# A change to a kernel

A Trainium2 kernel in raw Bass. Each change is traced through the code before it is run; then its result is given, and at the end why.

## The reference

~~~python
import numpy as np
import jax
import jax.numpy as jnp
def _softmax(x, axis=-1):
    return jax.nn.softmax(x, axis=axis)
def _gelu(x):
    return jax.nn.gelu(x, approximate=True)
def _silu(x):
    return jax.nn.silu(x)
def _sigmoid(x):
    return jax.nn.sigmoid(x)
def _layernorm(x, axis=-1, eps=1e-05):
    m = jnp.mean(x, axis=axis, keepdims=True)
    v = jnp.var(x, axis=axis, keepdims=True)
    return (x - m) / jnp.sqrt(v + eps)
def _scatter_add(tgt, idx, src, axis=0):
    return tgt.at[idx].add(src)
def _segment_sum(src, seg, n):
    return jax.ops.segment_sum(src, seg, n)
kernel_name = 'mk_macaron_d1_jaxref_r4_942f94'
def setup_inputs(seed: int=0):
    np.random.seed(seed)
    _w = jnp.asarray
    def _L0_attn_setup():
        import jax, jax.numpy as jnp
        import numpy as np
        D = 256
        M = 16
        H = D // M
        EPS = 1e-05
        def _rmsnorm(x, w, eps=EPS):
            var = jnp.mean(jnp.square(x), axis=-1, keepdims=True)
            return x * jax.lax.rsqrt(var + eps) * w
        key = jax.random.key(seed)
        ks = jax.random.split(key, 5)
        B, T = (4, 256)
        x = jax.random.normal(ks[0], (B, T, D), dtype=jnp.float32)
        norm_w = jnp.ones((D,), dtype=jnp.float32)
        s = 1.0 / np.sqrt(D)
        W_v = jax.random.uniform(ks[1], (D, D), dtype=jnp.float32, minval=-s, maxval=s)
        W_a = jax.random.uniform(ks[2], (H * M * (M + 1), D), dtype=jnp.float32, minval=-s, maxval=s)
        W_out = jax.random.uniform(ks[3], (D, D), dtype=jnp.float32, minval=-s, maxval=s)
        return {'x': x, 'norm_w': norm_w, 'W_v': W_v, 'W_a': W_a, 'W_out': W_out}
    _L0_attn_in = _L0_attn_setup()
    def _L0_ffn_setup():
        import jax, jax.numpy as jnp
        import numpy as np
        D, H, E, K, S = (256, 512, 8, 2, 1)
        B, L = (4, 512)
        key = jax.random.key(seed)
        ks = jax.random.split(key, 9)
        std = 0.02
        return {'x': jax.random.normal(ks[0], (B, L, D), dtype=jnp.float32), 'router_w': jax.random.normal(ks[1], (E, D), dtype=jnp.float32) * std, 'experts_bias': jnp.zeros((E,), dtype=jnp.float32), 'w1': jax.random.normal(ks[2], (E, D, H), dtype=jnp.float32) * std, 'w3': jax.random.normal(ks[3], (E, D, H), dtype=jnp.float32) * std, 'w2': jax.random.normal(ks[4], (E, H, D), dtype=jnp.float32) * std, 'sw1': jax.random.normal(ks[5], (S, D, H), dtype=jnp.float32) * std, 'sw3': jax.random.normal(ks[6], (S, D, H), dtype=jnp.float32) * std, 'sw2': jax.random.normal(ks[7], (S, H, D), dtype=jnp.float32) * std}
    _L0_ffn_in = _L0_ffn_setup()
    _d = {'L0_attn_x': _L0_attn_in['x'], 'L0_attn_norm_w': _L0_attn_in['norm_w'], 'L0_attn_W_v': _L0_attn_in['W_v'], 'L0_attn_W_a': _L0_attn_in['W_a'], 'L0_attn_W_out': _L0_attn_in['W_out'], 'L0_ffn_router_w': _L0_ffn_in['router_w'], 'L0_ffn_experts_bias': _L0_ffn_in['experts_bias'], 'L0_ffn_w1': _L0_ffn_in['w1'], 'L0_ffn_w3': _L0_ffn_in['w3'], 'L0_ffn_w2': _L0_ffn_in['w2'], 'L0_ffn_sw1': _L0_ffn_in['sw1'], 'L0_ffn_sw3': _L0_ffn_in['sw3'], 'L0_ffn_sw2': _L0_ffn_in['sw2']}
    _x0 = _d['L0_attn_x']
    _d['L0_attn_x'] = jax.random.normal(jax.random.fold_in(jax.random.key(seed), 1), (8, 512, 256), dtype=_x0.dtype)
    del _x0
    return _d
def reference(L0_attn_x, L0_attn_norm_w, L0_attn_W_v, L0_attn_W_a, L0_attn_W_out, L0_ffn_router_w, L0_ffn_experts_bias, L0_ffn_w1, L0_ffn_w3, L0_ffn_w2, L0_ffn_sw1, L0_ffn_sw3, L0_ffn_sw2):
    def _L0_attn_ref(x, norm_w, W_v, W_a, W_out):
        import jax, jax.numpy as jnp
        import numpy as np
        D = 256
        M = 16
        H = D // M
        EPS = 1e-05
        def _rmsnorm(x, w, eps=EPS):
            var = jnp.mean(jnp.square(x), axis=-1, keepdims=True)
            return x * jax.lax.rsqrt(var + eps) * w
        B, T, _ = x.shape
        h = _rmsnorm(x, norm_w)
        v = (h @ W_v.T).reshape(B, T, H, M)
        gate_logits = (h @ W_a.T).reshape(B, T, H, M, M + 1)
        gates = jax.nn.softmax(gate_logits, axis=-1)
        a0 = gates[..., 0]
        A = gates[..., 1:]
        A_t = jnp.moveaxis(A, 1, 0)
        u_t = jnp.moveaxis(a0 * v, 1, 0)
        def step(state, inp):
            At, ut = inp
            new = jnp.einsum('bhij,bhj->bhi', At, state) + ut
            return (new, new)
        init = jnp.zeros((B, H, M), dtype=x.dtype)
        _, ys = jax.lax.scan(step, init, (A_t, u_t))
        h_out = jnp.moveaxis(ys, 0, 1).reshape(B, T, D)
        return x + h_out @ W_out.T
    def _L0_ffn_ref(x, router_w, experts_bias, w1, w3, w2, sw1, sw3, sw2):
        import jax, jax.numpy as jnp
        import numpy as np
        D, H, E, K, S = (256, 512, 8, 2, 1)
        B, L = (4, 512)
        b, l, d = x.shape
        xf = x.reshape(-1, d)
        sg = jnp.einsum('td,sdh->tsh', xf, sw1)
        su = jnp.einsum('td,sdh->tsh', xf, sw3)
        shared_out = jnp.einsum('tsh,shd->td', jax.nn.silu(sg) * su, sw2)
        logits = xf @ router_w.T + experts_bias
        rw, sel = jax.lax.top_k(logits, K)
        rw = jax.nn.softmax(rw.astype(jnp.float32), axis=-1).astype(x.dtype)
        cw = (jax.nn.one_hot(sel, E, dtype=x.dtype) * rw[..., None]).sum(axis=1)
        g = jnp.einsum('td,edh->teh', xf, w1)
        u = jnp.einsum('td,edh->teh', xf, w3)
        eo = jax.nn.silu(g) * u
        moe_out = jnp.einsum('te,teh,ehd->td', cw, eo, w2)
        return (moe_out + shared_out).reshape(b, l, d)
    x = L0_attn_x
    x = x + 0.5 * _L0_ffn_ref(_layernorm(x, axis=-1), L0_ffn_router_w, L0_ffn_experts_bias, L0_ffn_w1, L0_ffn_w3, L0_ffn_w2, L0_ffn_sw1, L0_ffn_sw3, L0_ffn_sw2)
    x = x + _L0_attn_ref(_layernorm(x, axis=-1), L0_attn_norm_w, L0_attn_W_v, L0_attn_W_a, L0_attn_W_out)
    x = x + 0.5 * _L0_ffn_ref(_layernorm(x, axis=-1), L0_ffn_router_w, L0_ffn_experts_bias, L0_ffn_w1, L0_ffn_w3, L0_ffn_w2, L0_ffn_sw1, L0_ffn_sw3, L0_ffn_sw2)
    return x
_drawn_inputs = setup_inputs
def setup_inputs(seed=0):
    import zlib
    import numpy as np
    out = dict(_drawn_inputs(seed))
    spreads = {'L0_attn_norm_w': (1.0, 0.6), 'L0_ffn_experts_bias': (0.0, 0.8)}
    factors = {'L0_attn_W_v': 3.719,
     'L0_attn_W_a': 7.025,
     'L0_attn_W_out': 3.529,
     'L0_ffn_router_w': 5.204,
     'L0_ffn_w1': 4.477,
     'L0_ffn_w3': 4.433,
     'L0_ffn_w2': 4.428,
     'L0_ffn_sw1': 3.185,
     'L0_ffn_sw3': 3.133,
     'L0_ffn_sw2': 3.151}
    for name, (base, spread) in spreads.items():
        noise = np.random.default_rng([zlib.crc32(name.encode()), seed]).standard_normal(out[name].shape)
        drawn = base * np.exp(spread * noise) if base else spread * noise
        out[name] = jnp.asarray(drawn.astype(out[name].dtype))
    for name, factor in factors.items():
        out[name] = (out[name] * factor).astype(out[name].dtype)
    return out
~~~

## The kernel

This version passes the check below. Parts that the changes do not touch are left out, as marked.

~~~python
from contextlib import ExitStack
import concourse.bass as bass
from concourse import mybir
F32 = mybir.dt.float32
F16 = mybir.dt.float16
I32 = mybir.dt.int32
U32 = mybir.dt.uint32
ALU = mybir.AluOpType
ACT = mybir.ActivationFunctionType
AX = mybir.AxisListType
P = 128
BATCH, TIME, D = 8, 512, 256
STEPS = P // BATCH
TILES = TIME // STEPS
KD = D // P
HID = 512
HC = HID // P
NE = 8
ITEM = 256
SHARED = BATCH * TIME // ITEM
SPARSE = 2 * BATCH * TIME // ITEM + NE - 1
HEADS, M = 16, 16
GATE = M * (M + 1)
ROW = GATE + M
WS = 64.0
AS = 4.0
EPS = 1e-5
WEXP = 2 * (2 * KD * HID + HC * D)
O1H, O1L = 0, KD * HID
# ... lines 30 to 43 stand in the diff
        w = base + o_hi
        last = dve.scalar_tensor_tensor(out=g.wf[:, w + PART:w + 2 * PART], in0=raw[:, n * PART:(n + 1) * PART],
                                        scalar=WS, in1=g.wf[:, w:w + PART], op0=ALU.mult, op1=ALU.subtract)
    return last
# ... lines 48 to 56 left out
def load_inputs(nc, g, a):
    with ExitStack() as ctx:
        sem = lambda n: ctx.enter_context(nc.semaphore(n))
        x_in, small_in, iotas, tri, ident_z, consts, shared_in, shared_hi = map(sem, (
            "x_in", "small_in", "iotas", "tri", "ident_z", "consts", "shared_in", "shared_hi"))
        block = ctx.enter_context(nc.Block())
        @block.sync
        def _(sp):
# ... lines 65 to 72 left out
            sp.wait_ge(x_in, 16 * BATCH)
        @block.gpsimd
        def _(pool):
# ... lines 76 to 78 left out
                                   a["router_w"][:, k * P:(k + 1) * P].rearrange("e p -> p e")).then_inc(small_in, 16)
                pool.dma_start(g.nw, a["norm_w"].rearrange("(k p) -> p k", p=P)).then_inc(small_in, 16)
            pool.dma_start(g.bias, a["bias"].partition_broadcast(P)).then_inc(small_in, 16)
# ... lines 82 to 98 stand in the diff
            act.activation(g.rw[:, 0], g.rw_raw, ACT.Copy, scale=WS).then_inc(consts, 1)
            act.wait_ge(shared_in, 48)
            split_weights_high(act, g, NE * WEXP, staged(g, NE), ALL_PARTS).then_inc(shared_hi, 1)
        @block.vector
        def _(dve):
# ... lines 104 to 113 stand in the diff
def tile_statistics(g, dve, t, stat):
    dve.bn_stats(g.stats[:, bass.ds(t * 6, 6)], g.x2[:, bass.ds(t * D, D)]).then_inc(stat, 1)
def mean_and_variance(g, dve, stat):
    dve.wait_ge(stat, TILES)
    for t in range(TILES):
        last = dve.bn_aggr(g.mv3[:, t], g.stats[:, t * 6:(t + 1) * 6])
    last.then_inc(stat, 1)
    dve.wait_ge(stat, TILES + 1)
def refined_rsqrt(dve, out, root, value, eps, tmp, then):
    then(dve.reciprocal(out, root))
    then(dve.tensor_tensor(tmp, out, out, ALU.mult))
    then(dve.scalar_tensor_tensor(out=tmp, in0=value, scalar=eps, in1=tmp, op0=ALU.add, op1=ALU.mult))
    then(dve.tensor_scalar(tmp, tmp, -0.5, 1.5, ALU.mult, ALU.add))
# ... lines 127 to 132 stand in the diff
        w = g.work
        rows = [w[:, r * 512:(r + 1) * 512] for r in range(2)]
# ... lines 135 to 137 left out
        yst = [g.late[:, 8192 + r * 512:8704 + r * 512] for r in range(2)]
        gat = [g.late[:, r * D:(r + 1) * D] for r in range(GATHERS)]
        spare = [[w, 0, 1024], [g.late, 8192, 9472], [w, 3072, 4096]]
        def temp(n):
            for s in spare:
                if s[1] + n <= s[2]:
                    s[1] += n
                    return s[0][:, s[1] - n:s[1]]
            raise ValueError("no room")
# ... lines 147 to 149 left out
        member = temp(128).bitcast(F16)
        cum, slot_of, prod = temp(256), temp(256), temp(256)
# ... lines 152 to 158 stand in the diff
        gp, up_, yp = (g.psum[:, 0:2], g.psum[:, 2:4], g.psum[:, 4:6])
        tp, rp = g.psum[:, 6], g.psum[:, 7]
        tbank = [b.bitcast(F16).rearrange("p (l k t) -> p l k t", l=2, k=KD) for b in (tp, g.psum[:, 4])]
        router_ps = rp[:, 0:256]
# ... lines 163 to 177 stand in the diff
            stored = sem("stored")
# ... lines 179 to 198 stand in the diff
            def transposes(src, bank, done):
                for l in range(2):
                    for k in range(KD):
                        for s in range(2):
                            last = pe.transpose(bank[:, l, k, s * P:(s + 1) * P], src((s * 2 + l) * D + k * P), g.ident16)
                last.then_inc(done, 1)
            def token_rows(n):
# ... lines 206 to 211 left out
            def router(n, par):
                pe.wait_ge(r_xt, n + 1)
                for s in range(2):
                    col = n * 2 * NE + s * NE
                    i = 0
                    for k in range(KD):
                        for lx, lw in ((0, 0), (0, 1), (1, 0)):
                            last = pe.matmul(router_ps[:, bass.ds(col, NE)], xt[par][:, lx, k, s * P:(s + 1) * P],
# ... lines 220 to 230 left out
            router(SHARED - 1, 1)
            def ranks():
# ... lines 233 to 244 stand in the diff
                m = 2 * gi + h
                if h == 0:
                    pe.wait_ge(xt_ok, gi + 1)
                if not (isinstance(gi, int) and gi == 0):
                    pe.wait_ge(hid_ok, m - 1)
                for ps, o_hi, o_lo in ((gp, O1H, O1L), (up_, O3H, O3L)):
                    for c in range(2):
                        i = 0
                        for k in range(KD):
                            for lx, o in ((0, o_hi), (0, o_lo), (1, o_hi)):
                                off = o + k * HID + (2 * h + c) * P
                                last = pe.matmul(ps[:, h, c * ITEM:(c + 1) * ITEM], g.wf[:, bass.ds(wbase + off, P)],
# ... lines 257 to 259 left out
            def down(gi, par, h, wbase):
                m = 2 * gi + h
                pe.wait_ge(h_lo, m + 1)
                i = 0
                for c in range(2):
                    for lh, o in ((0, O2H), (0, O2L), (1, O2H)):
                        for s in range(2):
                            off = o + (2 * h + c) * D
                            last = pe.matmul(yp[:, par, s * D:(s + 1) * D],
                                             hb[2 * par + h][:, lh, c, s * P:(s + 1) * P],
                                             g.wf[:, bass.ds(wbase + off, D)],
                                             start=(h == 0 and i == 0), stop=(h == 1 and c == 1 and lh == 1),
                                             skip_group_check=True)
                            i += 1
                last.then_inc(dn_done, 1)
            def item(gi, par, wu, wd, rows_next, y_free):
                up(gi, par, 0, wu)
                rows_next()
                if wd is not None:
                    y_free()
                    down(gi - 1, 1 - par, 0, wd)
                up(gi, par, 1, wu)
                if wd is not None:
                    down(gi - 1, 1 - par, 1, wd)
            ws = NE * WEXP
            nothing = lambda: None
            shared_rows(0, 0)
            item(0, 0, ws, None, lambda: shared_rows(1, 1), nothing)
# ... lines 288 to 299 stand in the diff
            def expert(par):
                return pe.snap(reg[par], min_val=0, max_val=NE - 1) * WEXP
            pe.wait_ge(slots_ok, 1)
            if first:
                pe.wait_ge(split_lo, len(in_turn))
            else:
                pe.wait_ge(w_back, 16)
# ... lines 307 to 313 stand in the diff
                    load_expert(n + 1, 1 - par)
                item(gi, par, cur, before, ahead, lambda: pe.wait_ge(y_sh, gi - 2))
# ... lines 316 to 332 stand in the diff
                load_expert(n + 1, 0)
# ... lines 334 to 347 stand in the diff
            act.activation(g.std, g.mv3[:, :, 1], ACT.Sqrt, bias=g.eps, scale=1.0).then_inc(std, 1)
            def router(n, par):
# ... lines 350 to 352 left out
                act.activation(xt[par].rearrange("p l k t -> p (l k t)"), tbank[par].rearrange("p l k t -> p (l k t)"),
                               ACT.Copy).then_inc(r_xt, 1)
# ... lines 355 to 363 left out
            with act.Fori(1, SHARED // 2 - 1) as q:
                router(2 * q, 0)
                row_high(2 * q + 2, 0)
                router(2 * q + 1, 1)
# ... lines 368 to 376 stand in the diff
                    act.wait_ge(g.raw_in[u[1]], 48)
# ... lines 378 to 387 stand in the diff
                    act.wait_ge(up_done, last_up)
                act.activation(xt[par].rearrange("p l k t -> p (l k t)"), tbank[0].rearrange("p l k t -> p (l k t)"),
                               ACT.Copy).then_inc(xt_ok, 1)
            def half(gi, par, h):
                m = 2 * gi + h
                act.wait_ge(up_done, m + 1)
                if not (isinstance(gi, int) and gi == 0):
                    act.wait_ge(h_lo, m - 1)
                act.activation(hid[h], gp[:, h], ACT.Tanh, scale=0.5 / WS).then_inc(tanh_ok, 1)
# ... lines 397 to 402 left out
            def item(gi, par, nxt, y_copy):
                half(gi, par, 0)
                if nxt:
                    x_high(gi + 1, 1 - par, None if isinstance(gi, int) and gi == 0 else 2 * gi)
                hid_high(gi, par, 0)
                half(gi, par, 1)
                hid_high(gi, par, 1)
                y_copy()
            def y_stage(gi, par, n, first):
                act.wait_ge(dn_done, 2 * gi + 2)
                if not first:
                    act.wait_ge(y_out[par], first_free(n))
                act.activation(yst[par], yp[:, par], ACT.Copy).then_inc(y_sp, 1)
            def first_free(nh):
# ... lines 417 to 448 stand in the diff
                with dve.Fori(0, TILES // 8) as q:
                    for n in range(8):
                        tile_statistics(g, dve, 8 * q + n, stat)
                mean_and_variance(g, dve, stat)
            dve.engine_nop().then_inc(var_ok, 1)
            chain = [0]
            def then(ins):
                ins.then_inc(rt, 1)
                chain[0] += 1
                dve.wait_ge(rt, chain[0])
            dve.wait_ge(std, 1)
            refined_rsqrt(dve, g.rstd, g.std, g.mv3[:, :, 1], EPS, g.ms, then)
            def normalise(n, par):
                for s in range(2):
                    t = 2 * n + s
                    last = dve.tensor_scalar(hid[par][:, s * D:(s + 1) * D], g.x2[:, bass.ds(t * D, D)],
# ... lines 465 to 518 left out
            def slots():
# ... lines 520 to 528 left out
            def tiles():
                passed3 = passed.rearrange("p (n e) -> p n e", e=NE)
                then(dve.tensor_tensor(passed3, g.iota[:, NE + SHARED:].unsqueeze(2).broadcast_to((P, SPARSE, NE)),
# ... lines 532 to 542 stand in the diff
                dve.scalar_tensor_tensor(out=hid[h], in0=hid[h], scalar=1.0, in1=gp[:, h], op0=ALU.add, op1=ALU.mult).then_inc(s_ok, 1)
                dve.wait_ge(s_ok, m + 1)
                dve.scalar_tensor_tensor(out=hid[h], in0=hid[h], scalar=AS / (2 * WS * WS), in1=up_[:, h],
                                         op0=ALU.mult, op1=ALU.mult).then_inc(hid_ok, 1)
            def hid_low(gi, par, h):
                m = 2 * gi + h
                dve.wait_ge(h_hi, m + 1)
                dve.tensor_tensor(hb[2 * par + h][:, 1].rearrange("p c t -> p (c t)"), hid[h],
                                  hb[2 * par + h][:, 0].rearrange("p c t -> p (c t)"), ALU.subtract).then_inc(h_lo, 1)
            def add_y(gi, n, par):
                dve.wait_ge(dn_done, 2 * gi + 2)
                xs = g.x2[:, bass.ds(n * 2 * D, 2 * D)]
                dve.scalar_tensor_tensor(out=xs, in0=yp[:, par], scalar=0.5 / (WS * AS), in1=xs,
                                         op0=ALU.mult, op1=ALU.add).then_inc(y_sh, 1)
            def item(gi, par, add, extra=(None, None)):
                half(gi, par, 0)
                hid_low(gi, par, 0)
                if extra[0]:
                    extra[0]()
                half(gi, par, 1)
                hid_low(gi, par, 1)
                if add is not None:
                    add_y(gi - 1, add, 1 - par)
                if extra[1]:
                    extra[1]()
            item(0, 0, None, (best_logits, best_experts))
# ... lines 569 to 633 stand in the diff
                for k in range(2):
                    n = 2 * t + k
                    r = n % GATHERS
                    if n >= GATHERS:
                        pool.wait_ge(added, n - GATHERS + 1)
                    pool.indirect_dma_start(gat[r], None, g.outs,
                                            bass.IndirectOffsetOnAxis(ap=g.slot[:, k * TILES + t:k * TILES + t + 1], axis=0)
# ... lines 641 to 648 stand in the diff
                    load_weight(sp, a, KEPT - 1 - n // 3, n % 3, piece[n % 2], piece_in[n % 2])
# ... lines 650 to 681 stand in the diff
                                     g.x[b * STEPS:(b + 1) * STEPS, r * per_round:(r + 1) * per_round]).then_inc(stored, 16)
                sp.wait_ge(stored, 16 * BATCH * (TILES // per_round))
# ... lines 684 to 688 left out
def attention(nc, g, a):
    with ExitStack() as ctx:
        def sem(n):
            return ctx.enter_context(nc.semaphore(f"att_{n}"))
        w = g.work
        at = [0]
# ... lines 695 to 713 left out
        raw = [over[:, r * 512:(r + 1) * 512] for r in range(4)]
        late = g.late.bitcast(F16)
# ... lines 716 to 728 left out
        raw_in = [sem(f"raw_in{r}") for r in range(4)]
# ... lines 730 to 737 left out
        y_out, y_in = sem("y_out"), sem("y_in")
# ... lines 739 to 977 left out
            def then(ins):
                ins.then_inc(rc, 1)
                chain[0] += 1
                dve.wait_ge(rc, chain[0])
# ... lines 982 to 1085 left out
def build(nc, a, out):
    g = Core()
    with ExitStack() as ctx:
        def sb(name, shape, dt):
            return ctx.enter_context(nc.sbuf_tensor(name, shape, dt))[:]
        g.x2 = sb("x_tokens", [P, TILES * D], F32)
        g.x = g.x2.rearrange("p (n d) -> p n d", d=D)
        g.wf = sb("expert_weights", [P, (NE + 1) * WEXP], F16)
        late_words = 2 * KD * HEADS * GATE // 2 + 2 * KD * D
        g.late = sb("gate_weights", [P, late_words], F32)
        g.xn = g.late[:, 0:TILES * D]
        g.xn16 = g.xn.bitcast(F16)
        g.work_words = 6144
        g.work = sb("work", [P, g.work_words], F32)
# ... lines 1100 to 1102 left out
        g.before = sb("before", [P, P], F16)
        g.rw_raw = sb("router_raw", [P, KD, NE], F32)
        g.rw = sb("router_weights", [P, 2, KD, NE], F16)
        g.nw = sb("norm_weights", [P, KD], F32)
# ... lines 1107 to 1113 stand in the diff
        g.mv3 = g.mv.rearrange("p (t c) -> p t c", c=2)
        g.std, g.rstd, g.rms, g.ms, g.hs, g.xa, g.xb, g.hb = (sb(n, [P, TILES], F32) for n in (
            "std", "rstd", "rms", "ms", "hs", "xa", "xb", "hb"))
        g.cw = sb("expert_shares", [P, 2 * TILES], F32)
        g.slot = sb("slots_of_tokens", [P, 2 * TILES], U32)
# ... lines 1119 to 1131 stand in the diff
        ffn(nc, g, "f1", a, None)
        attention(nc, g, a)
# ... lines 1134 to 1152 left out
~~~

## The check

Each version is built for the chip and then run in the instruction-level simulator with its race detector on. The run must end, and the outputs must be finite and agree with the reference within bounds. A version can fail by a data race, a semaphore race, a deadlock, NaN or inf, wrong values, a read of memory that it has not written, or a refusal by the build. The simulator fills memory that was never written with NaN and refuses most reads of bytes that still belong to an earlier tile.

## Change 1, to the kernel above

~~~diff
--- before.py
+++ after.py
@@ -30,14 +30,29 @@
 O3H, O3L = 2 * KD * HID, 3 * KD * HID
 O2H, O2L = 4 * KD * HID, 4 * KD * HID + HC * D
 KEPT = 2
-EARLY = 12
-GATHERS = 16
+GATHERS = 12
+ROUND = 8
+SLOT_TILES = SPARSE * ITEM // P
+PAIRS = 2 * TILES
+CHUNK = 16
 PART = KD * HID
 class Core:
     pass
 def split_weights_high(act, g, base, raw, parts):
     for n, o_hi in enumerate(parts):
         last = act.activation(g.wf[:, base + o_hi:base + o_hi + PART], raw[:, n * PART:(n + 1) * PART], ACT.Copy, scale=WS)
+    return last
+def scale_weights(act, raw, parts):
+    n = len(parts) * PART
+    return act.activation(raw[:, 0:n], raw[:, 0:n], ACT.Copy, scale=WS)
+def split_scaled(act, pool, g, base, raw, parts, high):
+    for n, o_hi in enumerate(parts):
+        w = base + o_hi
+        if high:
+            last = act.activation(g.wf[:, w:w + PART], raw[:, n * PART:(n + 1) * PART], ACT.Copy)
+        else:
+            last = pool.tensor_tensor(g.wf[:, w + PART:w + 2 * PART], raw[:, n * PART:(n + 1) * PART],
+                                      g.wf[:, w:w + PART], ALU.subtract)
     return last
 def split_weights_low(dve, g, base, raw, parts):
     for n, o_hi in enumerate(parts):
@@ -82,17 +97,20 @@
             pool.memset(g.ident, 0.0).then_inc(ident_z, 1)
             pool.memset(g.ones, 1.0).then_inc(ident_z, 1)
             pool.memset(g.before, 1.0).then_inc(ident_z, 1)
-            pool.memset(g.zeros, 0.0).then_inc(tri, 1)
             pool.memset(g.eps, EPS).then_inc(tri, 1)
             pool.iota(g.iota_i[:, 0:NE], pattern=[[1, NE]], base=0, channel_multiplier=0).then_inc(iotas, 1)
             pool.iota(g.iota_i[:, NE:NE + SHARED], pattern=[[ITEM, SHARED]], base=0, channel_multiplier=0).then_inc(iotas, 1)
-            pool.iota(g.iota_i[:, NE + SHARED:], pattern=[[1, SPARSE]], base=0, channel_multiplier=0).then_inc(iotas, 1)
+            c = NE + SHARED + SPARSE
+            pool.iota(g.iota_i[:, NE + SHARED:c], pattern=[[1, SPARSE]], base=0, channel_multiplier=0).then_inc(iotas, 1)
+            pool.iota(g.iota_i[:, c:c + TILES], pattern=[[P, TILES]], base=-BATCH * TIME // 2,
+                      channel_multiplier=1).then_inc(iotas, 1)
+            pool.iota(g.iota_i[:, c + TILES:c + TILES + P], pattern=[[1, P]], base=0, channel_multiplier=0).then_inc(iotas, 1)
             pool.wait_ge(ident_z, 3)
             pool.affine_select(out=g.ident, in_=g.ident, compare_op=ALU.not_equal, fill=1.0, base=0,
                                pattern=[[-1, P]], channel_multiplier=1).then_inc(tri, 1)
             pool.affine_select(out=g.before, in_=g.before, compare_op=ALU.is_gt, fill=0.0, base=0,
                                pattern=[[1, P]], channel_multiplier=-1).then_inc(tri, 1)
-            pool.wait_ge(tri, 4)
+            pool.wait_ge(tri, 3)
         @block.scalar
         def _(act):
             act.wait_ge(small_in, 16 * (KD + 2))
@@ -104,10 +122,13 @@
             dve.wait_ge(consts, 1)
             dve.scalar_tensor_tensor(out=g.rw[:, 1], in0=g.rw_raw, scalar=WS, in1=g.rw[:, 0],
                                      op0=ALU.mult, op1=ALU.subtract)
-            dve.wait_ge(iotas, 3)
-            dve.tensor_copy(g.iota, g.iota_i)
+            dve.wait_ge(iotas, 5)
+            c = NE + SHARED + SPARSE
+            dve.tensor_copy(g.iota, g.iota_i[:, 0:c])
+            dve.tensor_copy(g.token, g.iota_i[:, c:c + TILES])
+            dve.tensor_copy(g.lanes, g.iota_i[:, c + TILES:c + TILES + P])
             dve.tensor_scalar(g.nws, g.nw, WS, None, ALU.mult)
-            dve.wait_ge(tri, 4)
+            dve.wait_ge(tri, 3)
             dve.tensor_copy(g.ident16, g.ident)
             dve.wait_ge(shared_hi, 1)
             split_weights_low(dve, g, NE * WEXP, staged(g, NE), ALL_PARTS)
@@ -127,6 +148,7 @@
     then(dve.tensor_tensor(out, out, tmp, ALU.mult))
 def ffn(nc, g, tag, a, out):
     first, final = a is not None, out is not None
+    early = 12 if first else 8
     with ExitStack() as ctx:
         def sem(n):
             return ctx.enter_context(nc.semaphore(f"{tag}_{n}"))
@@ -152,7 +174,11 @@
         fills = temp(NE * SHARED)
         ntile, tend, count = temp(NE), temp(NE), temp(NE)
         passed = temp(SPARSE * NE)
-        slot_f, ediff = temp(64), temp(32)
+        ediff = temp(32)
+        slot_f, slot_a, slot_b = (g.late[:, 9472 + n * PAIRS:9472 + (n + 1) * PAIRS] for n in range(3))
+        lane_hot = [v.bitcast(F16).rearrange("p (c l) -> p c l", l=P) for v in (w[:, 0:1024], w[:, 3072:4096])]
+        tile_hot = [g.late[:, 8192 + r * 640:8192 + r * 640 + CHUNK * SLOT_TILES // 2].bitcast(F16).rearrange(
+            "p (c a) -> p c a", a=SLOT_TILES) for r in range(2)]
         logit3, best3, besti3 = (v.rearrange("p (t e) -> p t e", e=NE) for v in (logit, best, besti))
         chosen3 = chosen.rearrange("p (k t) -> p k t", k=2)
         cum3 = cum.rearrange("p (e t) -> p e t", e=NE)
@@ -163,15 +189,14 @@
         def xn_part(n, l):
             return g.xn16[:, bass.ds(n * 4 * D, 4 * D)].rearrange("p (s l d) -> p s l d", s=2, l=2)[:, :, l]
         (stat, var_ok, std, r_rows, r_t, r_xt, r_hi, r_lo, r_mm, rt, diff_ok, e_ok, member_ok, rank_ok, slots_ok,
-         scattered, t_done, xt_ok, up_done, tanh_ok, s_ok, hid_ok, h_hi, h_lo, dn_done, y_sh, y_sp,
+         lanes_ok, tiles_ok, inv_ok, tok_ok, xn_saved, t_done, xt_ok, up_done, tanh_ok, s_ok, hid_ok, h_hi, h_lo, dn_done, y_sh, y_sp,
          added) = map(sem, (
              "stat", "var_ok", "std", "r_rows", "r_t", "r_xt", "r_hi", "r_lo", "r_mm", "rt", "diff_ok", "e_ok",
-             "member_ok", "rank_ok", "slots_ok", "scattered", "t_done", "xt_ok", "up_done",
+             "member_ok", "rank_ok", "slots_ok", "lanes_ok", "tiles_ok", "inv_ok", "tok_ok", "xn_saved", "t_done", "xt_ok", "up_done",
              "tanh_ok", "s_ok", "hid_ok", "h_hi", "h_lo", "dn_done", "y_sh", "y_sp", "added"))
         if first:
-            zeroed, w_saved, split_hi, split_lo, new_stat = map(sem, (
-                "zeroed", "w_saved", "split_hi", "split_lo", "new_stat"))
-            piece_in = [sem("piece_in0"), sem("piece_in1")]
+            w_saved, scaled, split_hi, split_lo, new_stat = map(sem, ("w_saved", "scaled", "split_hi", "split_lo", "new_stat"))
+            piece_in = [g.raw_in[NE - 1], g.raw_in[NE - 2]]
         else:
             w_back = sem("w_back")
         if final:
@@ -179,20 +204,27 @@
         rows_sp = [sem("rows_sp0"), sem("rows_sp1")]
         y_out = [sem("y_out0"), sem("y_out1")]
         gat_in = g.gat_in
-        gathers_before = 0 if first else 2 * TILES // GATHERS
+        def gathers_with(r):
+            return len(range(r, PAIRS, GATHERS))
         piece = [w[:, 0:PART], g.late[:, 8192:8192 + PART]]
         n_whole, n_pieces = NE - KEPT, 3 * KEPT
-        units = {item: [] for item in range(EARLY)}
+        units = {item: [] for item in range(SHARED)}
         for n in range(n_whole):
-            units[3 + n].append(("expert", NE - 1 - n))
+            units[(0, 0, 1, 1, 2, 3)[n]].append(("expert", NE - 1 - n))
         for n in range(n_pieces):
-            units[EARLY - 5 + n if n < 2 else EARLY - 4 + n // 2].append(("piece", n))
-        in_turn = [u for item in range(EARLY) for u in units[item]]
+            units[7 + n // 2].append(("piece", n))
+        in_turn = [u for item in range(SHARED) for u in units[item]]
         def unit(u):
             kind, n = u
             if kind == "expert":
                 return in_turn.index(u), n * WEXP, staged(g, n), ALL_PARTS
             return in_turn.index(u), (KEPT - 1 - n // 3) * WEXP, piece[n % 2], ALL_PARTS[n % 3:n % 3 + 1]
+        slot_f_all = g.late[:, 9472:9472 + SLOT_TILES]
+        def tile_one_hot(eng, c, n):
+            j = c * CHUNK + n
+            t = j % TILES
+            return eng.tensor_scalar(tile_hot[c % 2][:, n], g.lanes[:, 0:SLOT_TILES], slot_a[:, j:j + 1],
+                                     g.token[:, t:t + 1], ALU.is_equal, ALU.mult)
         block = ctx.enter_context(nc.Block())
         @block.tensor
         def _(pe):
@@ -233,12 +265,20 @@
                 pe.wait_ge(member_ok, 1)
                 pe.matmul(rp[:, 0:256], g.before, member, start=True, stop=True)
                 pe.matmul(rp[:, 256:512], g.ones, member, start=True, stop=True).then_inc(rank_ok, 1)
+            def tokens_of_slots(c):
+                pe.wait_ge(lanes_ok, c + 1)
+                pe.wait_ge(tiles_ok, c + 1)
+                for n in range(CHUNK):
+                    last = pe.matmul(rp[:, 0:SLOT_TILES], lane_hot[c % 2][:, n], tile_hot[c % 2][:, n],
+                                     start=(c == 0 and n == 0), stop=((c + 1) * CHUNK == PAIRS and n == CHUNK - 1),
+                                     skip_group_check=True)
+                last.then_inc(inv_ok, 1)
             def shared_rows(gi, n):
                 if not (isinstance(gi, int) and gi == 0):
                     pe.wait_ge(xt_ok, gi)
                 transposes(token_rows(n), tbank[0], t_done)
             def sparse_rows(gi, half, par):
-                pe.wait_ge(rows_sp[par], 16 * (half - EARLY // 2) + 16)
+                pe.wait_ge(rows_sp[par], 32 * (half - early // 2) + 32)
                 pe.wait_ge(xt_ok, gi)
                 transposes(lambda c: rows[par].bitcast(F16)[:, c:c + P], tbank[0], t_done)
             def up(gi, par, h, wbase):
@@ -288,12 +328,18 @@
             item(1, 1, ws, ws, lambda: shared_rows(2, 2), nothing)
             ranks()
             item(2, 0, ws, ws, lambda: shared_rows(3, 3), nothing)
-            with pe.Fori(0, (EARLY - 4) // 2) as q:
-                m, n = 2 * q + 3, 2 * q + 4
-                item(m, 1, ws, ws, lambda: shared_rows(m + 1, m + 1), lambda: pe.wait_ge(y_sh, m - 2))
-                item(n, 0, ws, ws, lambda: shared_rows(n + 1, n + 1), lambda: pe.wait_ge(y_sh, n - 2))
-            gi = EARLY - 1
-            item(gi, 1, ws, ws, lambda: sparse_rows(EARLY, EARLY // 2, 0), lambda: pe.wait_ge(y_sh, gi - 2))
+            for n in range(3, 7):
+                item(n, n % 2, ws, ws, lambda: shared_rows(n + 1, n + 1), lambda: pe.wait_ge(y_sh, n - 2))
+                if n >= 5:
+                    tokens_of_slots(2 * (n - 5))
+                    tokens_of_slots(2 * (n - 5) + 1)
+            if early > 8:
+                with pe.Fori(0, (early - 8) // 2) as q:
+                    m, n = 2 * q + 7, 2 * q + 8
+                    item(m, 1, ws, ws, lambda: shared_rows(m + 1, m + 1), lambda: pe.wait_ge(y_sh, m - 2))
+                    item(n, 0, ws, ws, lambda: shared_rows(n + 1, n + 1), lambda: pe.wait_ge(y_sh, n - 2))
+            gi = early - 1
+            item(gi, 1, ws, ws, lambda: sparse_rows(early, early // 2, 0), lambda: pe.wait_ge(y_sh, gi - 2))
             reg = [pe.alloc_register(f"{tag}_expert{r}") for r in range(2)]
             def load_expert(n, par):
                 pe.reg_load(reg[par], g.texp[0:1, bass.ds(n, 1)])
@@ -307,7 +353,7 @@
             load_expert(0, 0)
             before = ws
             for n in range(3):
-                gi, par = EARLY + n, n % 2
+                gi, par = early + n, n % 2
                 cur = expert(par)
                 def ahead():
                     sparse_rows(gi + 1, (gi + 1) // 2, 1 - par)
@@ -316,17 +362,17 @@
                 before = cur
             with pe.Fori(0, (SPARSE - 5) // 2) as q:
                 n = 2 * q + 3
-                gi = EARLY + n
+                gi = early + n
                 before, cur = expert(0), expert(1)
                 def ahead_of_even():
-                    sparse_rows(gi + 1, q + EARLY // 2 + 2, 0)
+                    sparse_rows(gi + 1, q + early // 2 + 2, 0)
                     load_expert(n + 1, 0)
                 def ahead_of_odd():
-                    sparse_rows(gi + 2, q + EARLY // 2 + 2, 1)
+                    sparse_rows(gi + 2, q + early // 2 + 2, 1)
                     load_expert(n + 2, 1)
                 item(gi, 1, cur, before, ahead_of_even, lambda: pe.wait_ge(y_sp, n - 2))
                 item(gi + 1, 0, expert(0), cur, ahead_of_odd, lambda: pe.wait_ge(y_sp, n - 1))
-            n, gi = SPARSE - 2, EARLY + SPARSE - 2
+            n, gi = SPARSE - 2, early + SPARSE - 2
             before, cur = expert(0), expert(1)
             def ahead_of_last():
                 sparse_rows(gi + 1, (gi + 1) // 2, 0)
@@ -334,14 +380,18 @@
             item(gi, 1, cur, before, ahead_of_last, lambda: pe.wait_ge(y_sp, n - 2))
             last_e = expert(0)
             g0 = gi + 2
-            item(gi + 1, 0, last_e, cur, lambda: shared_rows(g0, EARLY), lambda: pe.wait_ge(y_sp, n - 1))
-            item(g0, 1, ws, last_e, lambda: shared_rows(g0 + 1, EARLY + 1), lambda: pe.wait_ge(y_sp, n))
-            item(g0 + 1, 0, ws, ws, lambda: shared_rows(g0 + 2, EARLY + 2), lambda: pe.wait_ge(y_sp, n + 1))
-            item(g0 + 2, 1, ws, ws, lambda: shared_rows(g0 + 3, EARLY + 3), lambda: pe.wait_ge(y_sp, n + 2))
-            item(g0 + 3, 0, ws, ws, nothing, lambda: pe.wait_ge(y_sh, EARLY + 1))
-            pe.wait_ge(y_sh, EARLY + 2)
-            down(g0 + 3, 0, 0, ws)
-            down(g0 + 3, 0, 1, ws)
+            item(gi + 1, 0, last_e, cur, lambda: shared_rows(g0, early), lambda: pe.wait_ge(y_sp, n - 1))
+            item(g0, 1, ws, last_e, lambda: shared_rows(g0 + 1, early + 1), lambda: pe.wait_ge(y_sp, n))
+            item(g0 + 1, 0, ws, ws, lambda: shared_rows(g0 + 2, early + 2), lambda: pe.wait_ge(y_sp, n + 1))
+            item(g0 + 2, 1, ws, ws, lambda: shared_rows(g0 + 3, early + 3), lambda: pe.wait_ge(y_sp, n + 2))
+            for m in range(3, SHARED - early - 1):
+                item(g0 + m, 1 - m % 2, ws, ws, lambda: shared_rows(g0 + m + 1, early + m + 1),
+                     lambda: pe.wait_ge(y_sh, early + m - 2))
+            m = SHARED - early - 1
+            item(g0 + m, 0, ws, ws, nothing, lambda: pe.wait_ge(y_sh, early + m - 2))
+            pe.wait_ge(y_sh, early + m - 1)
+            down(g0 + m, 0, 0, ws)
+            down(g0 + m, 0, 1, ws)
         @block.scalar
         def _(act):
             act.wait_ge(var_ok, 1)
@@ -368,9 +418,6 @@
                 row_high(2 * q + 3, 1)
             router(SHARED - 2, 0)
             router(SHARED - 1, 1)
-            if first:
-                act.dma_start(g.slots.rearrange("(n p) d -> p n d", p=P),
-                              g.zeros.unsqueeze(1).broadcast_to((P, SPARSE * ITEM // P, D))).then_inc(zeroed, 16)
             def split(u):
                 n, base, raw, parts = unit(u)
                 if u[0] == "expert":
@@ -378,10 +425,12 @@
                     if u[1] + 2 < NE:
                         act.wait_ge(split_lo, in_turn.index(("expert", u[1] + 2)) + 1)
                 else:
-                    act.wait_ge(piece_in[u[1] % 2], 16 * (u[1] // 2 + 1))
+                    act.wait_ge(piece_in[u[1] % 2], 48 + 16 * (u[1] // 2 + 1))
                     if u[1] % 3 == 0:
                         act.wait_ge(split_lo, in_turn.index(("expert", KEPT - 1 - u[1] // 3 + 2)) + 1)
-                split_weights_high(act, g, base, raw, parts).then_inc(split_hi, 1)
+                scale_weights(act, raw, parts).then_inc(scaled, 1)
+                act.wait_ge(scaled, n + 1)
+                split_scaled(act, None, g, base, raw, parts, True).then_inc(split_hi, 1)
             def x_high(gi, par, last_up):
                 act.wait_ge(t_done, gi + 1)
                 if last_up is not None:
@@ -417,32 +466,33 @@
                 return 16 * nh
             nothing = lambda: None
             x_high(0, 0, None)
-            item(0, 0, True, nothing)
-            item(1, 1, True, nothing)
+            for n in range(2):
+                item(n, n, True, nothing)
+                for u in units[n] if first else []:
+                    split(u)
             act.wait_ge(diff_ok, 1)
             act.activation(ediff, ediff, ACT.Exp).then_inc(e_ok, 1)
             if first:
-                for n in range(2, EARLY):
+                for n in range(2, early):
                     item(n, n % 2, True, nothing)
                     for u in units[n]:
                         split(u)
             else:
-                with act.Fori(1, EARLY // 2) as q:
+                with act.Fori(1, early // 2) as q:
                     item(2 * q, 0, True, nothing)
                     item(2 * q + 1, 1, True, nothing)
-            gi = EARLY
+            gi = early
             item(gi, 0, True, nothing)
             item(gi + 1, 1, True, lambda: y_stage(gi, 0, 0, True))
             item(gi + 2, 0, True, lambda: y_stage(gi + 1, 1, 0, True))
             with act.Fori(0, (SPARSE - 3) // 2) as q:
-                b = EARLY + 2 * q + 3
+                b = early + 2 * q + 3
                 item(b, 1, True, lambda: y_stage(b - 1, 0, q + 1, False))
                 item(b + 1, 0, True, lambda: y_stage(b, 1, q + 1, False))
-            gi = EARLY + SPARSE
+            gi = early + SPARSE
             item(gi, 1, True, lambda: y_stage(gi - 1, 0, SPARSE // 2, False))
-            item(gi + 1, 0, True, nothing)
-            item(gi + 2, 1, True, nothing)
-            item(gi + 3, 0, False, nothing)
+            for m in range(1, SHARED - early):
+                item(gi + m, 1 - m % 2, m < SHARED - early - 1, nothing)
         @block.vector
         def _(dve):
             if first:
@@ -532,11 +582,26 @@
                                        tend.unsqueeze(1).broadcast_to((P, SPARSE, NE)), ALU.is_ge))
                 then(dve.tensor_reduce(prod[:, 0:SPARSE], passed3, AX.X, ALU.add))
                 then(dve.tensor_scalar(g.texp, prod[:, 0:SPARSE], NE - 1.0, None, ALU.min))
+            def places():
+                then(dve.tensor_scalar(slot_a, slot_f, 1.0 / P, 0.5 - 0.5 / P, ALU.mult, ALU.subtract))
+                then(dve.tensor_scalar(slot_a, slot_a, 12582912.0, None, ALU.add))
+                then(dve.tensor_scalar(slot_a, slot_a, 12582912.0, None, ALU.subtract))
+                then(dve.scalar_tensor_tensor(out=slot_b, in0=slot_a, scalar=-float(P), in1=slot_f, op0=ALU.mult, op1=ALU.add))
                 dve.engine_nop().then_inc(slots_ok, 1)
-            def split(u):
-                n, base, raw, parts = unit(u)
-                dve.wait_ge(split_hi, n + 1)
-                split_weights_low(dve, g, base, raw, parts).then_inc(split_lo, 1)
+            def one_hots(c):
+                if c >= 2:
+                    dve.wait_ge(inv_ok, c - 1)
+                for n in range(CHUNK):
+                    j = c * CHUNK + n
+                    last = dve.tensor_scalar(lane_hot[c % 2][:, n], g.lanes, slot_b[:, j:j + 1], None, ALU.is_equal)
+                    if n % 2 == 0:
+                        last = tile_one_hot(dve, c, n)
+                last.then_inc(lanes_ok, 1)
+            def decode():
+                dve.wait_ge(inv_ok, PAIRS // CHUNK)
+                then(dve.tensor_scalar(slot_f_all, rp[:, 0:SLOT_TILES], BATCH * TIME / 2.0, None, ALU.add))
+                then(dve.tensor_copy(g.tok, slot_f_all))
+                dve.engine_nop().then_inc(tok_ok, 1)
             def half(gi, par, h):
                 m = 2 * gi + h
                 dve.wait_ge(tanh_ok, m + 1)
@@ -569,65 +634,75 @@
             item(1, 1, 0, (members, None))
             item(2, 0, 1, (shares, counts))
             item(3, 1, 2, (slots, tiles))
-            if first:
-                for n in range(3, EARLY):
-                    if n > 3:
-                        item(n, n % 2, n - 1)
-                    for u in units[n]:
-                        split(u)
-            else:
-                with dve.Fori(2, EARLY // 2) as q:
+            places()
+            item(4, 0, 3, (lambda: one_hots(0), lambda: one_hots(1)))
+            item(5, 1, 4, (None, lambda: one_hots(2)))
+            item(6, 0, 5, (lambda: one_hots(3), decode))
+            item(7, 1, 6)
+            if early > 8:
+                with dve.Fori(4, early // 2) as q:
                     item(2 * q, 0, 2 * q - 1)
                     item(2 * q + 1, 1, 2 * q)
-            item(EARLY, 0, EARLY - 1)
+            item(early, 0, early - 1)
             with dve.Fori(0, (SPARSE - 1) // 2) as q:
-                b = EARLY + 2 * q + 1
+                b = early + 2 * q + 1
                 item(b, 1, None)
                 item(b + 1, 0, None)
-            def combine(t, r, k, cnt):
-                dve.wait_ge(gat_in[r], cnt)
-                xs = g.x2[:, bass.ds(t * D, D)]
-                if k == 1:
-                    dve.wait_ge(added, 2 * t + 1)
-                dve.scalar_tensor_tensor(out=xs, in0=gat[r], scalar=g.cw[:, bass.ds(t + k * TILES, 1)], in1=xs,
-                                         op0=ALU.mult, op1=ALU.add).then_inc(added, 1)
-            def combine_tiles(t, rounds, n0, n1):
-                for n in range(n0, n1):
-                    for k in range(2):
-                        combine(t + n, 2 * n + k, k, 16 * rounds + 16 * gathers_before + 16)
-                    if first:
-                        dve.wait_ge(added, 2 * (t + n) + 2)
-                        tile_statistics(g, dve, t + n, new_stat)
-            b, per_round = EARLY + SPARSE, GATHERS // 2
+            def combine(t):
+                for k in range(2):
+                    n = 2 * t + k
+                    r = n % GATHERS
+                    earlier = n // GATHERS + (0 if first else gathers_with(r))
+                    dve.wait_ge(gat_in[r], 16 * earlier + 16)
+                    xs = g.x2[:, t * D:(t + 1) * D]
+                    if k == 1:
+                        dve.wait_ge(added, n)
+                    dve.scalar_tensor_tensor(out=xs, in0=gat[r], scalar=g.cw[:, t + k * TILES:t + k * TILES + 1], in1=xs,
+                                             op0=ALU.mult, op1=ALU.add).then_inc(added, 1)
+                if first:
+                    dve.wait_ge(added, 2 * t + 2)
+                    tile_statistics(g, dve, t, new_stat)
+            b, per_item = early + SPARSE, 3 if first else 4
             item(b, 1, None)
-            item(b + 1, 0, EARLY)
-            item(b + 2, 1, EARLY + 1)
-            combine_tiles(0, 0, 0, per_round // 2)
-            item(b + 3, 0, EARLY + 2)
-            combine_tiles(0, 0, per_round // 2, per_round)
-            add_y(b + 3, EARLY + 3, 0)
-            with dve.Fori(1, TILES // per_round) as q:
-                combine_tiles(q * per_round, q, 0, per_round)
+            for m in range(1, SHARED - early):
+                item(b + m, 1 - m % 2, early + m - 1)
+                for t in range(per_item * (m - 1), per_item * m):
+                    combine(t)
+            add_y(b + SHARED - early - 1, SHARED - 1, 0)
+            for t in range(per_item * (SHARED - early - 1), TILES):
+                combine(t)
             if first:
                 mean_and_variance(g, dve, new_stat)
         @block.gpsimd
         def _(pool):
+            def split(u):
+                n, base, raw, parts = unit(u)
+                pool.wait_ge(split_hi, n + 1)
+                split_scaled(None, pool, g, base, raw, parts, False).then_inc(split_lo, 1)
+            before_slots = n_whole
+            if first:
+                for u in in_turn[:before_slots]:
+                    split(u)
             pool.wait_ge(slots_ok, 1)
+            for c in range(PAIRS // CHUNK):
+                if c >= 2:
+                    pool.wait_ge(inv_ok, c - 1)
+                for n in range(1, CHUNK, 2):
+                    last = tile_one_hot(pool, c, n)
+                last.then_inc(tiles_ok, 1)
             if first:
-                pool.wait_ge(zeroed, 16)
-            for t in range(TILES):
-                for k in range(2):
-                    pool.indirect_dma_start(g.slots, bass.IndirectOffsetOnAxis(ap=g.slot[:, k * TILES + t:k * TILES + t + 1], axis=0),
-                                            g.xn[:, t * D:(t + 1) * D], None).then_inc(scattered, 16)
-            def store(n, par):
-                first = pool.snap(n * ITEM)
-                pool.wait_ge(y_sp, n + 1)
-                pool.dma_start(g.outs[bass.ds(first, ITEM)].rearrange("(s p) d -> p s d", p=P),
-                               yst[par].rearrange("p (s d) -> p s d", s=2)).then_inc(y_out[par], 16)
-            with pool.Fori(0, SPARSE // 2) as q:
-                store(2 * q, 0)
-                store(2 * q + 1, 1)
-            store(SPARSE - 1, 0)
+                for u in in_turn[before_slots:]:
+                    split(u)
+                pool.wait_ge(split_lo, len(in_turn))
+            pool.wait_ge(tok_ok, 1)
+            pool.wait_ge(xn_saved, 16)
+            for n in range(SPARSE):
+                if n >= 2:
+                    pool.wait_ge(t_done, early + n - 1)
+                for s in range(2):
+                    c = 2 * n + s
+                    pool.indirect_dma_start(rows[n % 2][:, s * D:(s + 1) * D], None, g.xn_dram,
+                                            bass.IndirectOffsetOnAxis(ap=g.tok[:, c:c + 1], axis=0)).then_inc(rows_sp[n % 2], 16)
             pool.wait_ge(y_out[0], 16 * (SPARSE // 2 + 1))
             pool.wait_ge(y_out[1], 16 * (SPARSE // 2))
             for t in range(TILES):
@@ -641,8 +716,11 @@
                                             ).then_inc(gat_in[r], 16)
         @block.sync
         def _(sp):
+            sp.wait_ge(r_lo, SHARED)
+            sp.dma_start(g.xn_dram.rearrange("(t p) d -> p t d", p=P),
+                         g.xn.rearrange("p (t d) -> p t d", d=D)).then_inc(xn_saved, 16)
             if first:
-                sp.wait_ge(slots_ok, 1)
+                sp.wait_ge(inv_ok, PAIRS // CHUNK)
                 for n in range(n_pieces):
                     if n >= 2:
                         sp.wait_ge(split_lo, in_turn.index(("piece", n - 2)) + 1)
@@ -650,32 +728,29 @@
                 sp.wait_ge(split_lo, len(in_turn))
             else:
                 sp.dma_start(g.wf[:, KEPT * WEXP:NE * WEXP], g.w_dram).then_inc(w_back, 16)
-            sp.wait_ge(scattered, 16 * 2 * TILES)
-            def load(n, par, gi):
+            def store(n, par):
                 start = sp.snap(n * ITEM)
-                if not (isinstance(n, int) and n < 2):
-                    sp.wait_ge(t_done, gi - 1)
-                sp.dma_start(rows[par].rearrange("p (s d) -> p s d", s=2),
-                             g.slots[bass.ds(start, ITEM)].rearrange("(s p) d -> p s d", p=P)).then_inc(rows_sp[par], 16)
-            load(0, 0, EARLY)
-            load(1, 1, EARLY + 1)
+                sp.wait_ge(y_sp, n + 1)
+                sp.dma_start(g.outs[bass.ds(start, ITEM)].rearrange("(s p) d -> p s d", p=P),
+                             yst[par].rearrange("p (s d) -> p s d", s=2)).then_inc(y_out[par], 16)
             loops = (SPARSE - 3) // 2
             with sp.Fori(0, loops) as q:
-                n = 2 * q
-                load(n + 2, 0, EARLY + n + 2)
-                load(n + 3, 1, EARLY + n + 3)
+                store(2 * q, 0)
+                store(2 * q + 1, 1)
                 if first:
                     bit = (NE - KEPT) * WEXP // loops
                     sp.dma_start(g.w_dram[:, bass.ds(q * bit, bit)],
                                  g.wf[:, bass.ds(q * bit + KEPT * WEXP, bit)]).then_inc(w_saved, 16)
-            load(SPARSE - 1, 0, EARLY + SPARSE - 1)
+            store(SPARSE - 3, 0)
+            store(SPARSE - 2, 1)
+            store(SPARSE - 1, 0)
             if first:
                 sp.wait_ge(w_saved, 16 * loops)
             if final:
                 sp.wait_ge(y_sh, SHARED)
-                per_round = GATHERS // 2
+                per_round = ROUND
                 for r in range(TILES // per_round):
-                    sp.wait_ge(added, GATHERS * (r + 1))
+                    sp.wait_ge(added, 2 * per_round * (r + 1))
                     for b in range(BATCH):
                         t0 = r * per_round * STEPS
                         sp.dma_start(out[b, t0:t0 + per_round * STEPS].rearrange("(n t) d -> t n d", t=STEPS),
@@ -1107,7 +1182,10 @@
         g.nws = sb("scaled_norm_weights", [P, KD], F32)
         g.bias = sb("router_bias", [P, NE], F32)
         g.eps = sb("eps", [P, 1], F32)
-        g.iota_i = g.work[:, 1024:1024 + NE + SHARED + SPARSE].bitcast(I32)
+        g.iota_i = g.work[:, 1024:1024 + NE + SHARED + SPARSE + TILES + P].bitcast(I32)
+        g.token = sb("token_numbers", [P, TILES], F32)
+        g.lanes = sb("lanes", [P, P], F16)
+        g.tok = sb("tokens_of_slots", [P, SLOT_TILES], U32)
         g.iota = sb("iota", [P, NE + SHARED + SPARSE], F32)
         g.stats = sb("stats", [P, TILES * 6], F32)
         g.mv = sb("mean_var", [P, TILES * 2], F32)
@@ -1119,13 +1197,12 @@
         g.texp = sb("experts_of_tiles", [P, SPARSE], I32)
         g.psum = ctx.enter_context(nc.psum_tensor("psum", [P, 8, 512], F32))[:]
         rows = SPARSE * ITEM
-        g.slots = nc.dram_tensor("slot_rows", (rows, D), F32, kind="Internal").ap()
+        g.xn_dram = nc.dram_tensor("token_rows", (BATCH * TIME, D), F32, kind="Internal").ap()
         g.outs = nc.dram_tensor("slot_outputs", (rows, D), F32, kind="Internal").ap()
         g.w_dram = nc.dram_tensor("split_weights", (P, (NE - KEPT) * WEXP), F16, kind="Internal").ap()
         gd = [nc.dram_tensor(f"gates{r}", (P, HEADS * ROW), F32, kind="Internal").ap() for r in range(2)]
         g.g_dram = gd
         g.y_dram = nc.dram_tensor("head_outputs", (P, STEPS * M), F32, kind="Internal").ap()
-        g.zeros = g.late[:, late_words - D:late_words]
         g.raw_in = {e: ctx.enter_context(nc.semaphore(f"raw_in{e}")) for e in range(KEPT, NE)}
         g.gat_in = [ctx.enter_context(nc.semaphore(f"gat_in{r}")) for r in range(GATHERS)]
         load_inputs(nc, g, a)
~~~

### Trace

1. The hunks in order.
 - Constants: `GATHERS` 16→12, new `ROUND`, `SLOT_TILES`, `PAIRS`, `CHUNK`; new `scale_weights`, `split_scaled`.
 - `load_inputs`: the zeros memset goes; two more iotas; `tri` 4→3, `iotas` 3→5; `g.token`, `g.lanes` are filled.
 - `ffn`: `early` is 12 or 8; `slot_f/a/b` at `late[9472:]`; `lane_hot` on `w[0:1024]`, `w[3072:4096]`; `tile_hot` on `late[8192:9472]`.
 - Semaphores: `lanes_ok, tiles_ok, inv_ok, tok_ok, xn_saved, scaled` are new; `piece_in` reuses `raw_in[7]`, `raw_in[6]`.
 - PE: `tokens_of_slots` on bank 7, shared items redistributed. ACT: splits scale in place. DVE: `places`, `one_hots`, `decode`, new combine order. Pool: low splits, one-hots, row gathers. SP: saves xn, stores y.
 - Memory: three small tensors, `iota_i` grows, `slot_rows` becomes `token_rows`.

2. Sizes. TILES = 32, SHARED = 16, SPARSE = 39, SLOT_TILES = 78, PAIRS = 64, so four chunks. `lane_hot` needs 16·128/2 = 1024 words: exact. `tile_hot` needs 624 of its 640 words and ends at 9456. `late_words` = 8704+1024 = 9728; the three slot vectors end at 9664. `iota_i` is 8+16+39+32+128 = 223 words from 1024. Whether a hidden alias of `work` lies in 1087..1247 stands in left-out lines.

3. SBUF bytes: x 32768, wf 110592, late 38912, work 24576, together 206848. The usable figure in the Trainium skill's SBUF page is about 208 KiB = 212992, leaving 6144. Printed small tensors: 256+64+64+8+8+32+4+252+768+256+1024+256+256+156 = 3404. New: 128+256+312 = 696. That is 4100, leaving 2044 for three unseen lines. Identity and ones tensors would take about 1024. It probably fits; not fully closable.

4. Does the arithmetic invert slots properly? `slot_a` = round(slot/128 − 0.49609375). With slot = 128q+r the remainder lies in [−0.496, 0.496], so q results, through the 12582912 trick. `slot_b` = slot − 128q is the lane. Token values are 128t+p−2048, from −2048 to 2047, exact in fp16. The matmul gives out[lane, tile] = token−2048 for the single pair that holds the slot, and 0 for an empty one; `decode` adds 2048, so an empty slot names row 2048, a written, in-range row. `j % TILES` agrees with the `k * TILES + t` layout. Right.

5. PSUM bank 7. `start` is set only at c=0, n=0, so later matmuls add in columns 0..77. Rank results there are read in `slots` or before, prior to `places`, and PE waits `lanes_ok`, issued after `places`. Transposes for items use bank 6. `decode` reads after `inv_ok` 4, and no printed later write touches bank 7 in that block. No conflict.

6. Chunk handshakes. DVE issues chunks 0,1 in item 4, 2 after item 5, 3 inside item 6. PE runs 0,1 after item 5 and 2,3 after item 6. Could it cycle? Chunk 2 waits `inv_ok` 1 and chunk 3 waits 2, both given after PE item 5. That PE item needs `h_lo` from DVE item 4, and DVE item 5's `add_y(4)` needs only down(4), inside PE item 5. PE item 6 needs `hid_ok` 12, from item 5. `decode` follows `add_y(5)`, fed by PE item 6. No cycle. Pool writes odd tile rows, DVE even ones, disjoint; PE waits on both semaphores. The last DVE increment is on the n=15 lane row, after the n=14 tile row on a strict FIFO queue.

7. Does a one-hot overwrite a live temporary? The temporaries live in the same words. `member` was consumed before `rank_ok`, `ediff` is back by `e_ok`, and `slots`/`tiles` use DVE only and chain through `then`. Surviving `slot_a/b` lie beyond 9472. Pool starts at `slots_ok`, after all of them. `slot_f_all` covers slot_f and part of `slot_a`, but only once `inv_ok` is 4, by which time Pool's reads were counted in `tiles_ok`. Closed.

8. Weight splits. ACT order is experts 7,6 | 5,4 | 3 | 2 after items 0..3, pieces at 7,7,8,8,9,9; `in_turn` is the same. ACT scales in place, waits `scaled` n+1, writes high, then Pool subtracts after `split_hi`. Scaling by 64 is exact. Expert n waits for the low split of n+2. Pieces 0 and 3 wait 5 and 6. SP loads a piece after `inv_ok` 4, which orders both one-hot buffers. Pool does six splits, needing ACT only through item 3, and then waits `slots_ok`; DVE reaches that needing, through ACT, only low splits that Pool does before that wait. No deadlock.

9. Can reused `raw_in[7]` meet the wrong wait? It stands at 48 when expert 7 waits; pieces 0,2,4 take it to 64, 80, 96 against 48+16·(n//2+1). The wait for 48 precedes ACT item 1, hence the DVE chunks, `inv_ok` and the load. Each later load into that parity follows the previous piece's `split_lo`. `raw_in[6]` is alike.

10. xn in DRAM. SP waits `r_lo` 16, then saves; the gather waits `xn_saved` 16 on Pool. The DMA page of the Trainium skill orders a dependent DMA only by the full completion count, which this is. Layout `(t p) d` matches token 128t+p. The gathered row sits at `s*D` words, matching `(s*2 + l) * D` in fp16.

11. Row buffers. Each n adds 2·16 to `rows_sp[n%2]`; PE waits 32, 32, 64, 64, then in the loop 32(q+2)+32 for index 2q+4, the (q+3)th use: equal. Reuse at n=2 waits `t_done` early+1, the transpose of item early. The first gathers follow all splits (or `tok_ok`), so `w[0:1024]` is free.

12. Stores. The SP loop covers 0..35, then 36,37,38; `y_out` reaches 320 and 304, as Pool waits. w_dram bits: 36864/18 = 2048. `yst` over a piece: sparse rows exist only after every `split_lo`, so y_stage comes later.

13. Item ranges. First: PE runs 0..6, 7..10, 11; second ends at 7. DVE has 8..11 or none. Tail for early=8: m=3..6, then 7, parity `1 - m % 2` = 0 at 7. At m=3 the yp bank was last read for shared `early`, so y_sh early+1 = early+m−2. The final wait is early+m−1. ACT's tail agrees.

14. Combine. `gat` takes words 0..3071; late shared rows start at 4096 (early 8) or 6144, and the overwritten ones were saved and transposed. `gathers_with(r)` is 6 for r<4, else 5, matching `gat_in` carried between calls. Pool's n≥12 waits `added` n−11. In the second call, combine of tiles 24..27 follows adds of shared 12 and 13; `add_y(15)` precedes 28..31, with `added` waits before tile 30. In the first, statistics of tiles 0..8 follow both contributions. y_out for sparse 38 needs only ACT item b, so DVE's wait at m=1 is met.

15. Weighing. The riskiest access is the one-hot write over the temporaries and then the row gather over the same words; the `then` chain and `slots_ok` close the first, and `pool.wait_ge(tok_ok, 1)`, with the wait for `split_lo` in the first call, closes the second. What remains is unseen: aliases of `work` near 1087..1247 and about 2 KB of space. No fault follows from the printed lines; the forecast is a pass.

Verdict before the run: it passes the check (chance of passing: 81 in 100).

### Result

The version passed the check.

## Why change 1 passed

A near version gave wrong values:

~~~text
output 0 (8, 512, 256): relative error 1.097e-01 (under 2e-2 is asked for); farthest at (4, 10, 199): 10.28504753112793 for -3.8581371307373047
~~~

From that version to this one:

~~~diff
--- before.py
+++ after.py
@@ -585,6 +585,6 @@
             def places():
                 then(dve.tensor_scalar(slot_a, slot_f, 1.0 / P, 0.5 - 0.5 / P, ALU.mult, ALU.subtract))
-                then(dve.tensor_scalar(slot_a, slot_a, 8388608.0, None, ALU.add))
-                then(dve.tensor_scalar(slot_a, slot_a, 8388608.0, None, ALU.subtract))
+                then(dve.tensor_scalar(slot_a, slot_a, 12582912.0, None, ALU.add))
+                then(dve.tensor_scalar(slot_a, slot_a, 12582912.0, None, ALU.subtract))
                 then(dve.scalar_tensor_tensor(out=slot_b, in0=slot_a, scalar=-float(P), in1=slot_f, op0=ALU.mult, op1=ALU.add))
                 dve.engine_nop().then_inc(slots_ok, 1)
~~~

The easiest break is the rounding in `places()`. `slot_a` must be the whole tile number, because `tile_one_hot` compares it with the lanes 0 to 77 by `ALU.is_equal`.

The first line gives `slot/128 - 0.49609375`. That is negative for slots 0 to 63. Adding 12582912 (1.5 · 2^23) lands between 2^23 and 2^24 on either side of zero, where fp32 spacing is 1. The sum therefore rounds to an integer, and subtracting the constant returns the tile.

The near version added 8388608, which is 2^23. A negative value then falls below 2^23, where the spacing is 0.5. For slots 0 to 31 the value lies between -0.496 and -0.254. The sum becomes 8388607.5, so `slot_a` is -0.5 and `slot_b` is slot + 64. No lane equals -0.5, so these pairs add nothing to the matmul, and `decode` gives their slots row 2048. `g.slot` still sends their tokens to those outputs, so the shares multiply another token's result.

That gives finite wrong values, as the message's 1.097e-01 shows. Only these two constants differ. The message names no slot, so the link to slots 0 to 31 comes from arithmetic. The deciding rule is fp32 spacing applied to the code's constants; the Trainium skill supplies FP32 compute on the Vector engine.

On a chip. No chip run of this version is shown, and a pass in the simulator leaves that open.

The trace in hindsight. The forecast was right. Step 4 decided it: it found the remainder within ±0.496 and the tile recovered "through the 12582912 trick". It did not say why that constant works when the value is negative, which is exactly what the near version breaks. Step 15 ranked buffer reuse as riskiest instead.



Step 2's doubt about aliases of `work` and step 3's space doubt rested on left-out lines. The pass settles that the build had room and that no alias gave wrong values or a reported race. Step 5's claim that ranks are read "in `slots` or before" also rested on left-out lines.

To carry over. When a change rounds by adding and subtracting a large fp32 constant, check the spacing on both sides of the constant for the smallest and largest input; 2^23 fails for negative fractions where 1.5 · 2^23 holds.
